# Row-maximum pass on the Vector engine split into independent quarters, and the PSUM clearing at the start of the last layer tidied

A Trainium2 kernel in raw Bass, reviewed for correctness before it was run.

## The reference

~~~python
import numpy as np
import jax
import jax.numpy as jnp
def _softmax(x, axis=-1):
    return jax.nn.softmax(x, axis=axis)
def _gelu(x):
    return jax.nn.gelu(x, approximate=True)
def _silu(x):
    return jax.nn.silu(x)
def _sigmoid(x):
    return jax.nn.sigmoid(x)
def _layernorm(x, axis=-1, eps=1e-5):
    m = jnp.mean(x, axis=axis, keepdims=True)
    v = jnp.var(x, axis=axis, keepdims=True)
    return (x - m) / jnp.sqrt(v + eps)
def _scatter_add(tgt, idx, src, axis=0):
    return tgt.at[idx].add(src)
def _segment_sum(src, seg, n):
    return jax.ops.segment_sum(src, seg, n)
kernel_name = 'mk_adj_resnorm_d4_adj_64_5292ba'
def setup_inputs(seed: int = 0):
    np.random.seed(seed)
    _w = jnp.asarray
    def _rec_inputs():
        import jax
        import jax.numpy as jnp
        _gk = jax.random.key(seed)
        x = -9.806e-05 + 1 * jax.random.normal(jax.random.fold_in(_gk, 1), (8192, 64), jnp.float32)
        _a = jax.random.bernoulli(jax.random.fold_in(_gk, 2), 0.000488281, (8192, 8192))
        _a = jnp.logical_or(_a, jnp.swapaxes(_a, -1, -2))
        _a = jnp.logical_or(_a, jnp.eye(8192, dtype=bool))
        adj = _a.astype(jnp.int32)
        return x, adj
    x, adj = _rec_inputs()
    def _L0_gnn_setup():
        import jax, jax.numpy as jnp
        import numpy as np
        ALPHA = 0.2
        NEG_BIG = -9000000000000000.0
        key = jax.random.key(seed)
        k1, k2, k3, k4, k5 = jax.random.split(key, 5)
        N, M, F_in, F_out = (8192, 8192, 64, 64)
        item_embs = jax.random.normal(k1, (N, F_in), dtype=jnp.float32)
        entity_embs = jax.random.normal(k2, (M, F_in), dtype=jnp.float32)
        adj = jax.random.randint(k3, (N, M), 0, 2, dtype=jnp.int32)
        W = jax.random.normal(k4, (F_in, F_out), dtype=jnp.float32)
        a = jax.random.normal(k5, (2 * F_out, 1), dtype=jnp.float32)
        return {'item_embs': item_embs, 'entity_embs': entity_embs, 'adj': adj, 'W': W, 'a': a}
    _L0_gnn_all = _L0_gnn_setup()
    _L0_gnn_in = {k: v for k, v in _L0_gnn_all.items() if k in ('entity_embs', 'W', 'a', )}
    del _L0_gnn_all
    def _L1_gnn_setup():
        import jax, jax.numpy as jnp
        import numpy as np
        ALPHA = 0.2
        NEG_INF = -9000000000000000.0
        key = jax.random.key(seed)
        k1, k2, k3, k4 = jax.random.split(key, 4)
        N, F_IN, F_OUT = (1024, 64, 64)
        h = jax.random.normal(k1, (N, F_IN), dtype=jnp.float32)
        adj = jax.random.randint(k2, (N, N), 0, 2, dtype=jnp.int32)
        lim_W = 1.414 * np.sqrt(6.0 / (F_IN + F_OUT))
        W = jax.random.uniform(k3, (F_IN, F_OUT), minval=-lim_W, maxval=lim_W, dtype=jnp.float32)
        lim_a = 1.414 * np.sqrt(6.0 / (2 * F_OUT + 1))
        a = jax.random.uniform(k4, (2 * F_OUT, 1), minval=-lim_a, maxval=lim_a, dtype=jnp.float32)
        return {'h': h, 'adj': adj, 'W': W, 'a': a}
    _L1_gnn_all = _L1_gnn_setup()
    _L1_gnn_in = {k: v for k, v in _L1_gnn_all.items() if k in ('W', 'a', )}
    del _L1_gnn_all
    def _L2_gnn_setup():
        import jax, jax.numpy as jnp
        import numpy as np
        N = 8192
        F_IN = 64
        F_OUT = 64
        NEG_SLOPE = 0.01
        MASK_FILL = -1000000000000.0
        key = jax.random.key(seed)
        k1, k2, k3, k4 = jax.random.split(key, 4)
        x = jax.random.normal(k1, (N, F_IN), dtype=jnp.float32)
        adj_matrix = jax.random.randint(k2, (N, N), 0, 2, dtype=jnp.int32)
        W = jax.random.normal(k3, (F_IN, F_OUT), dtype=jnp.float32) * (1.0 / np.sqrt(F_IN))
        a = jax.random.normal(k4, (2 * F_IN, 1), dtype=jnp.float32) * (1.0 / np.sqrt(2 * F_IN))
        return {'x': x, 'adj_matrix': adj_matrix, 'W': W, 'a': a}
    _L2_gnn_all = _L2_gnn_setup()
    _L2_gnn_in = {k: v for k, v in _L2_gnn_all.items() if k in ('W', 'a', )}
    del _L2_gnn_all
    def _L3_gnn_setup():
        import jax, jax.numpy as jnp
        import numpy as np
        N = 16384
        D = 64
        key = jax.random.key(seed)
        k1, k2, k3 = jax.random.split(key, 3)
        x = jax.random.normal(k1, (N, D), dtype=jnp.float32)
        adj_mat = jax.random.randint(k2, (N, N), 0, 2, dtype=jnp.int32)
        U = jax.random.normal(k3, (D, D), dtype=jnp.float32)
        return {'x': x, 'adj_mat': adj_mat, 'U': U}
    _L3_gnn_all = _L3_gnn_setup()
    _L3_gnn_in = {k: v for k, v in _L3_gnn_all.items() if k in ('U', )}
    del _L3_gnn_all
    return {
        "x": x,
        "adj": adj,
        "L0_gnn_entity_embs": _L0_gnn_in["entity_embs"],
        "L0_gnn_W": _L0_gnn_in["W"],
        "L0_gnn_a": _L0_gnn_in["a"],
        "L1_gnn_W": _L1_gnn_in["W"],
        "L1_gnn_a": _L1_gnn_in["a"],
        "L2_gnn_W": _L2_gnn_in["W"],
        "L2_gnn_a": _L2_gnn_in["a"],
        "L3_gnn_U": _L3_gnn_in["U"],
    }
def reference(x, adj, L0_gnn_entity_embs, L0_gnn_W, L0_gnn_a, L1_gnn_W, L1_gnn_a, L2_gnn_W, L2_gnn_a, L3_gnn_U):
    import jax
    import jax.numpy as jnp
    def _L0_gnn_ref(item_embs, entity_embs, adj, W, a):
        import jax, jax.numpy as jnp
        import numpy as np
        ALPHA = 0.2
        NEG_BIG = -9000000000000000.0
        F_out = W.shape[1]
        Wh = item_embs @ W
        We = entity_embs @ W
        a1 = a[:F_out, 0]
        a2 = a[F_out:, 0]
        scores = (Wh @ a1)[:, None] + (We @ a2)[None, :]
        e = jnp.where(scores > 0, scores, ALPHA * scores)
        e = jnp.where(adj > 0, e, NEG_BIG)
        attention = jax.nn.softmax(e, axis=1)
        entity_emb_weighted = attention @ entity_embs
        h_prime = entity_emb_weighted + item_embs
        return jax.nn.elu(h_prime)
    def _L1_gnn_ref(h, adj, W, a):
        import jax, jax.numpy as jnp
        import numpy as np
        ALPHA = 0.2
        NEG_INF = -9000000000000000.0
        F_OUT = W.shape[1]
        Wh = h @ W
        a1, a2 = (a[:F_OUT, 0], a[F_OUT:, 0])
        e = (Wh @ a1)[:, None] + (Wh @ a2)[None, :]
        e = jax.nn.leaky_relu(e, negative_slope=ALPHA)
        scores = jnp.where(adj > 0, e, jnp.float32(NEG_INF))
        attention = jax.nn.softmax(scores, axis=1)
        h_prime = attention @ Wh
        return jax.nn.elu(h_prime)
    def _L2_gnn_ref(x, adj_matrix, W, a):
        import jax, jax.numpy as jnp
        import numpy as np
        N = 8192
        F_IN = 64
        F_OUT = 64
        NEG_SLOPE = 0.01
        MASK_FILL = -1000000000000.0
        h = x @ W
        a1 = a[:F_OUT, 0]
        a2 = a[F_OUT:, 0]
        f1 = h @ a1
        f2 = h @ a2
        e = jax.nn.leaky_relu(f1[:, None] + f2[None, :], NEG_SLOPE)
        e = jnp.where(adj_matrix > 0, e, MASK_FILL)
        attention = jax.nn.softmax(e, axis=1)
        h_prime = attention @ h
        return jax.nn.elu(h_prime)
    def _L3_gnn_ref(x, adj_mat, U):
        import jax, jax.numpy as jnp
        import numpy as np
        N = 16384
        D = 64
        a = adj_mat.astype(x.dtype)
        deg = a.sum(axis=0)
        agg = jnp.einsum('ji,jd->id', a, x)
        out = jax.nn.relu(agg @ U.T / deg[:, None])
        return out
    x = _layernorm(x + _L0_gnn_ref(x, L0_gnn_entity_embs, adj, L0_gnn_W, L0_gnn_a), axis=-1)
    x = _layernorm(x + _L1_gnn_ref(x, adj, L1_gnn_W, L1_gnn_a), axis=-1)
    x = _layernorm(x + _L2_gnn_ref(x, adj, L2_gnn_W, L2_gnn_a), axis=-1)
    x = _layernorm(x + _L3_gnn_ref(x, adj, L3_gnn_U), axis=-1)
    return x
_drawn_inputs = setup_inputs
def setup_inputs(seed=0):
    import zlib
    import numpy as np
    out = dict(_drawn_inputs(seed))
    spreads = {}
    factors = {}
    for name, (base, spread) in spreads.items():
        noise = np.random.default_rng([zlib.crc32(name.encode()), seed]).standard_normal(out[name].shape)
        drawn = base * np.exp(spread * noise) if base else spread * noise
        out[name] = jnp.asarray(drawn.astype(out[name].dtype))
    for name, factor in factors.items():
        out[name] = (out[name] * factor).astype(out[name].dtype)
    return out
~~~

## The kernel before

This version passed the check below.

Parts that the change does not touch are left out, as marked.

~~~python
from contextlib import ExitStack
import concourse.bass as bass
from concourse import mybir
ALU = mybir.AluOpType
ACT = mybir.ActivationFunctionType
AX_X = mybir.AxisListType.X
F32 = mybir.dt.float32
BF16 = mybir.dt.bfloat16
FP8 = mybir.dt.float8e4
I8 = mybir.dt.int8
I16 = mybir.dt.int16
I32 = mybir.dt.int32
P = 128
F = 64
FA = F + 1
SB = 8
PARTS = 3
MB = 112
BANK = 512
HB = 5
REST = BANK - (HB - 1) * MB
W = SB * P
UN = 16
NQ = 4
DEEP = 4
LAG = 3
GB = 4
PD = 4
NO_EDGE = -40
BIG = 2.0 ** 90
XP = PARTS * F + 1
TINY = 2.0 ** -100
EPS = 1e-5
SLOPES = (0.2, 0.2, 0.01)
def build(nc, x, adj, ent, W0, a0, W1, a1, W2, a2, UT, out):
    N = adj.shape[0]
    NB = N // P
    NS = N // W
    NP = NB // 2
    KT = NS * NB
    QW = N // NQ
    NG = NB // GB
    AHEAD = 5
    PQ = SB // 2
    fins3 = 3 * (NP - PQ + 1)
    EARLY = NB - 2 * SB
    PART_OPS = 5
    CH_BASE = 3 * NS * NS // 2
    Ws, As = (W0, W1, W2), (a0, a1, a2)
    ctx = ExitStack()
    with ctx:
        def sb(name, shape, dt):
            return ctx.enter_context(nc.sbuf_tensor(name, shape, dt))
        def sem(name):
            return ctx.enter_context(nc.semaphore(name))
        mask_dram = nc.dram_tensor("mask_bytes", [N, N], I8, kind="Internal")
        mask_rows = mask_dram[:, :].rearrange("(r p) n -> r p n", p=P)
        banks = mask_dram[:, :].rearrange("(s k n) (c w) -> s c n k w", k=W // BANK, n=BANK, w=W)
        mask_full = banks[:, :, 0:BANK - REST, :, :].rearrange("s c (b p) k w -> s c p k b w", p=MB)
        mask_rest = banks[:, :, BANK - REST:BANK, :, :]
        mask_chunks = mask_dram[:, :].rearrange("(s b p) (c w) -> s c p b w", p=P, b=SB, w=W)
        adj_quarters = adj.rearrange("(r p) (c w) -> r c p w", p=P, w=QW)
        x_cur = sb("x_cur", [P, NB, F], F32)
        h_aug = sb("h_aug", [P, NB, FA], F32)
        t_row = sb("t_row", [P, N], F32)
        d_row = sb("d_row", [P, 2 * W], F32)
        s2_ring = sb("s2_ring", [PARTS, 2 * W], BF16)
        s2_mask = sb("s2_mask", [P, W], BF16)
        ints = sb("ints", [P, NQ, QW], I32)
        rowmask = sb("rowmask", [P, 2, N], I8)
        chunk = sb("chunk", [P, 2, 2 * HB, W], I8)
        score = sb("score", [P, DEEP, W], F32)
        prob = sb("prob", [P, DEEP, W], F32)
        scrap = sb("scrap", [P, QW], I8)
        ident = sb("ident", [P, P], F32)
        ident_b = sb("ident_b", [P, P], BF16)
        ones = sb("ones", [P, P], F32)
        zeros_b = sb("zeros_b", [P, 512], BF16)
        a_cols = sb("a_cols", [F, 3, 2], F32)
        wgt_t = sb("wgt_t", [F, 3, F], F32)
        proj = sb("proj", [F, 3, F + 2], F32)
        ut = sb("ut", [F, F], F32)
        s_col = sb("s_col", [P, NB], F32)
        t_col = sb("t_col", [P, NB], F32)
        tn_col = sb("tn_col", [P, NB], F32)
        c_col = sb("c_col", [P, NB], F32)
        d_col = sb("d_col", [P, NB], F32)
        as_col = sb("as_col", [P, NB], F32)
        quarter_max = sb("quarter_max", [P, 2, NQ], F32)
        pair_max = sb("pair_max", [P, 2], F32)
        empty = sb("empty", [P, NB], F32)
        scale_col = sb("scale_col", [P, 1], F32)
        unscale = sb("unscale", [P, 1], F32)
        t_abs = sb("t_abs", [P, 1], F32)
        t_top = sb("t_top", [1, 2], F32)
        h_sum = sb("h_sum", [P, FA], F32)
        pr = sb("pr", [P, 12, 2], F32)
        s2_parts = sb("s2_parts", [P, 2, PARTS], BF16)
        d_diag = sb("d_diag", [P, 2, P], F32)
        h_tiles = sb("h_tiles", [P, 2, SB, FA], F32)
        acc_t = sb("acc_t", [FA, W], F32)
        acc_sb = sb("acc_sb", [P, SB, FA], F32)
        e_o = sb("e_o", [P, SB, F], F32)
        e_x = sb("e_x", [P, SB, F], F32)
        e_fill = sb("e_fill", [P, SB, FA], F32)
        e_small = sb("e_small", [P, 8, SB], F32)
        half = sb("half", [P, SB], F32)
        flat = score[:, :, :].rearrange("p a w -> p (a w)")
        stage = flat[:, 0:PD * GB * F].rearrange("p (i n) -> p i n", i=PD)
        flat = prob[:, :, :].rearrange("p a w -> p (a w)")
        xt_sb = flat[0:F, 0:PD * GB * P].rearrange("p (i n) -> p i n", i=PD)
        t_diag = flat[:, PD * GB * P:2 * PD * GB * P].rearrange("p (i b n) -> p i b n", i=PD, b=GB)
        x_parts = t_row[:, 0:NB * (XP + 1) // 2].bitcast(BF16).rearrange("p (b n) -> p b n", b=NB)
        adj_b = ints[:, :, :].rearrange("p i n -> p (i n)").bitcast(BF16).rearrange(
            "p (i b w) -> p i b w", i=2, b=SB)
        rest = h_aug[:, :, 0:F]
        acc3 = score[:, :, :].rearrange("p a w -> p (a w)")[:, 0:SB * XP].rearrange("p (b n) -> p b n", b=SB)
        agg_sb = prob[:, 0, 0:SB * F].rearrange("p (b n) -> p b n", b=SB)
        aggt_sb = prob[0:F, 1, :].rearrange("p (i n) -> p i n", i=2)
        z_ps = ctx.enter_context(nc.psum_tensor("z_ps", [P, 2, W], F32))
        acc_ps = ctx.enter_context(nc.psum_tensor("acc_ps", [P, 2, 512], F32))
        col_ps = ctx.enter_context(nc.psum_tensor("col_ps", [P, 512], F32))
        row_ps = ctx.enter_context(nc.psum_tensor("row_ps", [P, 512], F32))
        row_ps_b = row_ps[:, :].bitcast(BF16)
        edges8 = chunk[:, :, :, :].rearrange("p i b w -> p (i b w)").bitcast(FP8).rearrange(
            "p (i b w) -> p i b w", i=2, b=2 * HB)
        z_flat = z_ps[:, :, :].rearrange("p a w -> p (a w)")
        xt_ps = z_flat.rearrange("p (i n) -> p i n", i=PD)
        proj_ps = [bank[:, 0:GB * (F + 2)] for bank in (acc_ps[:, 0, :], acc_ps[:, 1, :], col_ps, row_ps)]
        turned = [bank[:, 0:SB // 2 * FA] for bank in (col_ps, row_ps)]
        PRIME = 2
# ... lines 132 to 135 left out
        consts_cast = sem("consts_cast")
        ints_in = [sem(f"ints_in{c}") for c in range(NQ)]
        bytes_done = sem("bytes_done")
        stored = [sem(f"stored{i}") for i in range(2)]
        rows_in = [sem(f"rows_in{i}") for i in range(2)]
        chunk_in = [sem(f"chunk_in{i}") for i in range(2)]
        pair_done = sem("pair_done")
        max_done = sem("max_done")
        stage_done = sem("stage_done")
        xt_ps_done = sem("xt_ps_done")
# ... lines 146 to 188 left out
        agg_step = sem("agg_step")
        agg_done = sem("agg_done")
        agg_sum = sem("agg_sum")
        aggt_ps_done = sem("aggt_ps_done")
# ... lines 193 to 199 left out
        def wait_alone(eng, which, value):
            eng.wait_ge(which, value)
            if not isinstance(value, int):
                eng.sem_inc(passed[eng.engine], 1)
        def layer_loop(eng, body, close, L):
# ... lines 205 to 224 left out
        def ends(closes):
            return isinstance(closes, int) and closes == NS
        def layer3_loop(eng, step, finish, beside=lambda g: None):
            for g in range(4):
# ... lines 229 to 244 left out
        LAST_FIN = NP - PQ
        PROJ = {0: (0, 1), 1: (2,), 2: (3,)}
        @block.sync
        def _(sp):
# ... lines 249 to 255 left out
            def load_ints(r, c):
                wait_alone(sp, bytes_done, NQ * r + c + 1)
                sp.dma_start(ints[:, c, :], adj_quarters[bass.ds(r, 1), c, :, :].rearrange("a p w -> (a p) w"))\
                  .then_inc(ints_in[c], 16)
            def store_rows(r, i):
                wait_alone(sp, bytes_done, NQ + NQ * r + NQ)
                sp.dma_start(mask_rows[bass.ds(r, 1), :, :].rearrange("a p n -> (a p) n"), rowmask[:, i, :])\
                  .then_inc(stored[i], 16)
            def load_rows(L, r, i):
                wait_alone(sp, max_done, NB * NQ * L + NQ * r + NQ)
                sp.dma_start(rowmask[:, i, :], mask_rows[bass.ds(r, 1), :, :].rearrange("a p n -> (a p) n"))\
                  .then_inc(rows_in[i], 16)
            def load_chunk(L, g, i):
# ... lines 269 to 274 left out
                sp.dma_start(blocks[PARTS:PARTS + REST, :, HB - 1, :], mask_rest[at[0], at[1], :, :, :]
                             .rearrange("s c p k w -> (s c p) k w")).then_inc(chunk_in[i], 16)
            for c in range(NQ):
                load_ints(0, c)
            with sp.Fori(0, AHEAD) as pair:
                for i in range(2):
                    for c in range(NQ):
                        load_ints(2 * pair + i + 1, c)
                    store_rows(2 * pair + i, i)
# ... lines 284 to 286 left out
            for L in range(3):
                if L > 0:
# ... lines 289 to 292 left out
                    wait_alone(sp, mask_ps_done, KT * L)
                else:
                    all_stored(PQ)
                load_chunk(L, 0, 0)
                def body(q, row_max_on, prepare, finish, last):
                    for i in range(2):
                        g = 2 * q + i
                        if not (last and i == 1):
                            if L == 0:
                                all_stored(q + AHEAD if row_max_on else NP)
                            wait_alone(sp, mask_ps_done, KT * L + SB * g)
                            load_chunk(L, g + 1, (i + 1) % 2)
                        if row_max_on:
                            r = 2 * (q + AHEAD) + i
                            final = isinstance(q, int) and q == NP - AHEAD - 1 and i == 1
                            if L == 0:
                                if not final:
# ... lines 310 to 333 left out
        def _(pool):
# ... lines 335 to 346 left out
            def prepare_pair(L, pi, steps):
# ... lines 348 to 353 left out
                cols = bass.ds(2 * pi, 2)
                wait_alone(pool, pair_done, NP * L + pi + 1)
                none = pr[:, 11, :]
                (edge, m1, m2, y, up, low, m, s2, r1, r2) = (pr[:, k, :] for k in range(10))
# ... lines 358 to 377 left out
            def finish_rows(L, first, lo, nb, count, steps):
# ... lines 379 to 400 left out
                wait_alone(pool, elu_exp, count + 1)
                pool.tensor_tensor(o, o, ex, ALU.add).then_inc(y_done, 1)
                normalise(then, rows, nb, count)
                return n[0]
            def normalise(then, rows, nb, count, extra=None):
# ... lines 406 to 410 left out
                then(pool.tensor_scalar(mu, sm, -1.0 / F, None, ALU.mult))
                if extra is not None:
                    then(pool.tensor_tensor(mu, mu, extra, ALU.add))
                then(pool.tensor_tensor(o, o, wide(mu), ALU.add))
                pool.tensor_tensor(ex, o, o, ALU.mult).then_inc(sq_done, 1)
                wait_alone(pool, var_done, count + 1)
                then(pool.tensor_scalar(v1, vs, 1.0 / F, EPS, ALU.mult, ALU.add))
                then(pool.tensor_tensor(rs, v1, half[:, 0:nb], ALU.pow))
                pool.tensor_tensor(x_cur[:, rows, :], o, wide(rs), ALU.mult).then_inc(x_done, 1)
            PREP = 16
            steps = 0
            for L in range(3):
                FIN_L = 2 + (2 if L == 0 else 1) + 2 + 2 + 2
# ... lines 424 to 429 left out
                def body(q, row_max_on, prepare, finish, opens, closes, L=L, base=base, fins=fins):
                    if prepare:
                        if finish:
                            before = base + PREP * q + FIN_L * (q - PQ)
                        else:
                            before = base + PREP * q
                        prepare_pair(L, q + PQ, before)
                        before = before + PREP
                    else:
                        before = base + PREP * (NP - PQ) + FIN_L * (q - PQ)
                    if finish:
# ... lines 441 to 446 left out
                wait_alone(pool, acc_done, 2 * NS * (L + 1))
                assert finish_rows(L, NB - SB, 0, SB, fins + NP - PQ, base) == FIN_L
                base += FIN_L
                steps = base
            fins = 3 * (NP - PQ + 1)
            AGG = 1
            FIN3 = 5
            with pool.Fori(0, NS) as jc:
                before = steps + (AGG + FIN3) * jc
                n = [0]
                def then(ins):
                    n[0] += 1
                    ins.then_inc(pool_step, 1)
                    wait_alone(pool, pool_step, before + n[0])
                wait_alone(pool, agg_done, 4 * jc + 4)
                then(pool.tensor_tensor(acc3[:, :, F:2 * F], acc3[:, :, F:2 * F], acc3[:, :, 2 * F:3 * F], ALU.add))
                pool.tensor_tensor(agg_sb, acc3[:, :, 0:F], acc3[:, :, F:2 * F], ALU.add).then_inc(agg_sum, 1)
                wait_alone(pool, relu_done, jc + 1)
                normalise(then, bass.ds(SB * jc, SB), SB, fins + jc, extra=e_small[:, 6, :])
                assert n[0] == AGG + FIN3
        @block.scalar
        def _(act):
            act.wait_ge(inputs_in, 16 * 11)
            act.sem_inc(bytes_done, NQ)
            act.sem_inc(exp_done, DEEP)
            act.sem_inc(adj_done_a, PRIME)
            act.sem_inc(xt_done, PD)
            act.sem_inc(trow_done, PD)
            def to_bytes(r, c, i):
                act.wait_ge(ints_in[c], 16 * (r + 1))
                act.wait_ge(max_done, NQ * r + c + 1)
                act.wait_ge(stored[i], 16 * (r // 2))
                act.activation(rowmask[:, i, c * QW:(c + 1) * QW], ints[:, c, :], ACT.Copy,
                               bias=float(NO_EDGE), scale=-float(NO_EDGE)).then_inc(bytes_done, 1)
            def copy_prepared(L, pi):
# ... lines 482 to 500 left out
            for L in range(3):
                if L == 0:
                    for n, src in zip(PROJ[L], (h_aug, x_cur)):
                        if n == 1:
                            act.wait_ge(x_in, 16)
                        for g4 in range(NG // PD):
                            project(n, g4, src)
                            to_bytes(n, g4, n)
                else:
                    n, = PROJ[L]
                    fins = (NP - PQ + 1) * (L - 1)
# ... lines 512 to 518 left out
                with act.Fori(0, NG // PD) as g4:
                    for i in range(PD):
                        g = PD * g4 + i
                        act.wait_ge(trow_ps_done, PD + NG * L + g + 1)
                        act.activation(t_row[:, bass.ds(GB * P * g, GB * P)], xt_ps[:, i, :], ACT.Copy)\
                           .then_inc(trow_done, 1)
                act.wait_ge(hsum_ps_done, L + 1)
                act.activation(h_sum[:, :], acc_ps[:, 0, 0:FA], ACT.Copy).then_inc(hsum_done, 1)
                if L == 0:
                    with act.Fori(1, AHEAD) as pair:
                        for i in range(2):
                            for c in range(NQ):
                                to_bytes(2 * pair + i, c, i)
                        copy_prepared(L, pair - 1)
                else:
                    with act.Fori(0, PQ) as pi:
                        copy_prepared(L, pi)
# ... lines 536 to 541 left out
                def body(q, row_max_on, prepare, finish, opens, closes, L=L, fins=fins):
# ... lines 543 to 545 left out
                    for u in range(UN):
# ... lines 547 to 549 left out
                        act.activation(prob[:, u % DEEP, :], score[:, u % DEEP, :], ACT.Exp,
                                       bias=t_col[:, bass.ds(k % NB, 1)]).then_inc(exp_done, 1)
                        if u == DEEP - 1:
                            stage_h(2 * q + 1, 1)
                        if u == SB + DEEP - 1 and not ends(closes):
                            stage_h(2 * q + 2, 0)
                        if opens is not None and u == 1:
                            copy_sums(opens - 1)
                        if opens is not None and u == 2:
                            copy_turned(opens - 1)
                        if convert and u % 2 and u < UN - 1:
# ... lines 561 to 566 left out
                def copy_sums(s, L=L):
                    act.wait_ge(pv_done, DEEP + KT * L + NB * (s + 1))
                    for i in range(2):
                        act.activation(acc_t[:, 512 * i:512 * i + 512], acc_ps[0:FA, i, :], ACT.Copy)\
# ... lines 571 to 587 left out
            def copy_columns(jc, k):
                if k == 0:
                    act.wait_ge(agg_step, PRIME + NS * jc + NS)
                    act.wait_ge(x_done, fins3 + jc)
                    for i in range(4):
                        act.activation(acc3[:, 2 * i:2 * i + 2, :],
                                       z_flat[:, 512 * i:512 * i + 2 * XP].rearrange("p (b n) -> p b n", b=2),
                                       ACT.Copy).then_inc(agg_done, 1)
                if k == 1:
                    for i in range(2):
                        act.wait_ge(aggt_ps_done, 2 * jc + i + 1)
                        act.activation(aggt_sb[:, i, :], acc_ps[0:F, i, :], ACT.Copy).then_inc(aggt_done, 1)
            def beside(g):
                if g == 1:
                    elu(SB, 2 * (NP - PQ + 1) + LAST_FIN)
            layer3_loop(act, to_bf16, copy_columns, beside)
        @block.vector
        def _(dve):
            dve.sem_inc(max_done, 2 * NQ)
            dve.sem_inc(adj_done, PRIME)
            dve.sem_inc(proj_done, PD)
            dve.sem_inc(score_done, PRIME)
            dve.memset(chunk[0:PARTS, :, :, :].rearrange("p i b w -> p (i b w)").bitcast(I16), 0x3838)\
               .then_inc(consts_cast, 1)
            dve.wait_ge(consts_done, 6)
            dve.wait_ge(inputs_in, 16 * 11)
            dve.tensor_copy(ident_b[:, :], ident[:, :]).then_inc(consts_cast, 1)
            for half in range(W // BANK):
                for b in range(HB):
                    at = BANK * half + MB * b
                    width = min(MB, BANK * (half + 1) - at)
                    dve.tensor_scalar(s2_mask[:, at:at + width], d_diag[:, 0, 0:width], BIG, None, ALU.mult)\
                       .then_inc(consts_cast, 1)
            dve.wait_ge(wt_ps_done, 1)
            dve.tensor_copy(wgt_t[:, :, :], col_ps[0:F, 0:3 * F].rearrange("p (l f) -> p l f", l=3)).then_inc(wt_done, 1)
            dve.wait_ge(wa_ps_done, 1)
            dve.tensor_copy(proj[:, :, F:F + 2], row_ps[0:F, 0:6].rearrange("p (l f) -> p l f", l=3))\
               .then_inc(consts_cast, 1)
            steps = [0]
            def then(ins):
                steps[0] += 1
                ins.then_inc(dve_step, 1)
                dve.wait_ge(dve_step, steps[0])
            def row_max_quarter(L, r, c, i):
                if L == 0:
                    wait_alone(dve, bytes_done, NQ + NQ * r + c + 1)
                elif c == 0:
                    wait_alone(dve, rows_in[i], 16 * ((NB // 2) * (L - 1) + r // 2 + 1))
                wait_alone(dve, max_done, 2 * NQ + NB * NQ * L + NQ * r + c)
                start = quarter_max[:, i, c - 1:c] if c else -3.0e38
                dve.tensor_tensor_reduce(scrap[:, :], rowmask[:, i, c * QW:(c + 1) * QW],
                                         t_row[:, c * QW:(c + 1) * QW], 1.0, start, ALU.add, ALU.max,
                                         quarter_max[:, i, c:c + 1]).then_inc(max_done, 1)
            def pair_max_out(L, pair):
                dve.wait_ge(max_done, 2 * NQ + NB * NQ * L + 2 * NQ * (pair + 1))
                dve.wait_ge(prep_done, NP * L + pair)
                dve.tensor_copy(pair_max[:, :], quarter_max[:, :, NQ - 1]).then_inc(pair_done, 1)
            def recip(nb, count):
                dve.wait_ge(fixed, count + 1)
                dve.reciprocal(e_small[:, 0, 0:nb], e_small[:, 6, 0:nb]).then_inc(recip_done, 1)
            def sums(nb, count):
                dve.wait_ge(y_done, count + 1)
                dve.tensor_reduce(e_small[:, 1, 0:nb], e_o[:, 0:nb, :], AX_X, ALU.add).then_inc(sum_done, 1)
            def squares(nb, count):
                dve.wait_ge(sq_done, count + 1)
                dve.tensor_reduce(e_small[:, 3, 0:nb], e_x[:, 0:nb, :], AX_X, ALU.add).then_inc(var_done, 1)
            def take_projected(L, n, g4):
                for i in range(PD):
                    g = PD * g4 + i
                    rows = bass.ds(GB * g, GB)
                    dve.wait_ge(proj_ps_done, PD + NG * n + g + 1)
                    got = proj_ps[i].rearrange("p (b f) -> p b f", b=GB)
                    if L > 0:
                        dve.tensor_copy(h_aug[:, rows, 0:F], got[:, :, 0:F])
                    if n != 0:
                        last = dve.tensor_copy(s_col[:, rows], got[:, :, F])
                    if n != 1:
                        last = dve.tensor_copy(t_col[:, rows], got[:, :, F + 1])
                    last.then_inc(proj_done, 1)
            parts = [x_parts[:, :, F * k:F * k + F] for k in range(PARTS)]
            def part_step(k, lo, hi):
                x, left, part = x_cur[:, lo:hi, :], rest[:, lo:hi, :], [p[:, lo:hi, :] for p in parts]
                if k == 0:
                    then(dve.tensor_copy(part[0], x))
                if k == 1:
                    then(dve.tensor_tensor(left, x, part[0], ALU.subtract))
                if k == 2:
                    then(dve.tensor_copy(part[1], left))
                if k == 3:
                    then(dve.tensor_tensor(left, left, part[1], ALU.subtract))
                if k == 4:
                    dve.memset(x_parts[:, lo:hi, PARTS * F:XP], 1.0)
                    dve.tensor_copy(part[2], left).then_inc(parts_done, 1)
            for L in range(3):
                a = SLOPES[L]
                if L > 0:
                    dve.wait_ge(pv_done, DEEP + KT * L)
                    dve.wait_ge(prep_done, NP * L)
                if L == 0:
                    for n in PROJ[L]:
                        with dve.Fori(0, NG // PD) as g4:
                            take_projected(L, n, g4)
                else:
                    n, = PROJ[L]
                    last_fin = (NP - PQ + 1) * (L - 1) + LAST_FIN
# ... lines 693 to 702 left out
                dve.tensor_scalar(c_col[:, :], t_col[:, :], a - 1.0, None, ALU.mult)
                dve.tensor_reduce(t_abs[:, :], t_col[:, :], AX_X, ALU.max, apply_absolute_value=True)\
                   .then_inc(abs_done, 1)
                dve.wait_ge(abs_t_done, L + 1)
                then(dve.tensor_reduce(t_top[:, 0:1], col_ps[0:1, 0:P], AX_X, ALU.max))
                then(dve.tensor_scalar(t_top[:, 0:1], t_top[:, 0:1], TINY, None, ALU.max))
                dve.tensor_scalar(t_top[:, 1:2].bitcast(I32), t_top[:, 0:1].bitcast(I32), 0x7F800000, None,
                                  ALU.bitwise_and).then_inc(top_done, 1)
# ... lines 711 to 723 left out
                with dve.Fori(0, AHEAD) as pair:
                    for i in range(2):
                        for c in range(NQ):
                            row_max_quarter(L, 2 * pair + i, c, i)
                    pair_max_out(L, pair)
# ... lines 729 to 733 left out
                def body(q, row_max_on, prepare, finish, opens, closes, L=L, fins=fins):
                    for u in range(UN):
                        k = UN * q + u
                        dve.wait_ge(mask_ps_done, KT * L + k + 1)
                        dve.wait_ge(exp_done, KT * L + k + 1)
                        if closes is not None and not ends(closes) and u == UN - 1:
                            dve.wait_ge(prep_rows_done, 2 * (NP * L + PQ + 1 + q))
                            switch(closes)
                        dve.scalar_tensor_tensor(out=score[:, u % DEEP, :], in0=d_row[:, bass.ds(W * (q // PQ % 2), W)],
                                                 scalar=c_col[:, bass.ds(k % NB, 1)], in1=z_ps[:, u % 2, :],
                                                 op0=ALU.max, op1=ALU.add).then_inc(score_done, 1)
                        if row_max_on and u % 2:
                            i, c = u // SB, (u % SB) // 2
# ... lines 747 to 769 left out
            def beside(g):
# ... lines 771 to 774 left out
                if g == 3:
                    squares(SB, last_fin)
                    dve.wait_ge(x_done, fins3)
                    for k in range(PART_OPS):
                        part_step(k, EARLY, NB)
            base = steps[0] + PART_OPS - 1
            def finish_columns(jc, k):
                count = fins3 + jc
                if k == 0:
                    dve.wait_ge(agg_done, 4 * jc + 4)
                    dve.reciprocal(e_small[:, 0, :], acc3[:, :, PARTS * F]).then_inc(dve_step, 1)
                    dve.wait_ge(dve_step, base + 2 * jc + 1)
                    dve.tensor_scalar(e_small[:, 6, :], e_small[:, 0, :], 0.0, None, ALU.mult)
                if k == 2:
# ... lines 789 to 793 left out
                    dve.scalar_tensor_tensor(out=e_o[:, :, :], in0=e_o[:, :, :], scalar=0.0,
                                             in1=x_cur[:, bass.ds(SB * jc, SB), :], op0=ALU.max, op1=ALU.add)\
                       .then_inc(relu_done, 1)
                    dve.wait_ge(relu_done, jc + 1)
                    dve.tensor_reduce(e_small[:, 1, :], e_o[:, :, :], AX_X, ALU.add).then_inc(sum_done, 1)
                if k == 3:
                    dve.wait_ge(sq_done, count + 1)
                    dve.tensor_reduce(e_small[:, 3, :], e_x[:, :, :], AX_X, ALU.add).then_inc(var_done, 1)
            layer3_loop(dve, to_bf16, finish_columns, beside)
            assert steps[0] == base
        @block.tensor
        def _(pe):
# ... lines 806 to 842 left out
            def add_tile(L, q, u):
# ... lines 844 to 851 left out
                last.then_inc(pv_done, 1)
            def clear(banks, width):
                for bank in banks:
                    pe.matmul(bank, zeros_b[:, 0:bank.shape[0]], zeros_b[:, 0:width], start=True, stop=False,
                              skip_group_check=True)
            for L in range(3):
# ... lines 858 to 882 left out
                with pe.Fori(0, NG // PD) as g4:
                    for i in range(PD):
# ... lines 885 to 887 left out
                        pe.matmul(xt_ps[:, i, :], ones[:, :], t_diag[:, i, :, :].rearrange("p b n -> p (b n)"),
                                  start=True, stop=True).then_inc(trow_ps_done, 1)
                clear([acc_ps[:, 0, 0:FA]], FA)
                with pe.Fori(0, NB - 1) as b:
                    pe.matmul(acc_ps[:, 0, 0:FA], ones[:, :], h_aug[:, bass.ds(b, 1), :]
                              .rearrange("p a f -> p (a f)"), start=False, stop=False, skip_group_check=True)
                pe.matmul(acc_ps[:, 0, 0:FA], ones[:, :], h_aug[:, NB - 1, :], start=False, stop=True,
                          skip_group_check=True).then_inc(hsum_ps_done, 1)
                with pe.Fori(0, PQ) as pi:
                    prepare_rows(L, pi, 0)
                pe.wait_ge(switched, NS * L + 1)
                pe.wait_ge(trow_done, PD + NG * (L + 1))
                pe.wait_ge(hsum_done, L + 1)
                clear([acc_ps[0:FA, i, :] for i in range(2)], 512)
                for u in range(LAG):
                    mask_tile(L, 0, u, u == 0)
                def body(q, row_max_on, prepare, finish, opens, closes, L=L):
                    for u in range(UN):
                        add_tile(L, q, u)
                        if opens is not None and u == 1:
                            turn(opens - 1)
                        if prepare and u == 8:
                            prepare_rows(L, q + PQ, q // PQ)
                        ahead = u + LAG
                        if opens is not None and u == 0:
                            continue
                        if ahead < UN:
                            mask_tile(L, q, ahead, ahead % SB == 0)
                        elif not ends(closes):
                            if closes is not None and ahead == UN:
                                wait_alone(pe, switched, NS * L + closes + 1)
                            mask_tile(L, q + 1, ahead - UN, ahead == UN)
                    if closes is not None and not ends(closes):
                        mask_tile(L, q + 1, LAG, False)
                def close(s, L=L):
                    pe.wait_ge(acc_t_done, 2 * (NS * L) + 2 * (s + 1))
                    if not (isinstance(s, int) and s == NS - 1):
                        clear([acc_ps[0:FA, i, :] for i in range(2)], 512)
                def turn(s, L=L):
                    ready = PQ * (s + 2)
                    pe.wait_ge(prep_rows_done, 2 * (NP * L + (min(ready, NP) if isinstance(s, int) else ready)))
                    for i in range(2):
                        for b in range(SB // 2):
                            at = P * (SB // 2 * i + b)
                            last = pe.transpose(turned[i][:, FA * b:FA * b + FA], acc_t[:, at:at + P],
                                                ident[0:FA, 0:FA])
                        last.then_inc(turned_done, 1)
                layer_loop(pe, body, close, L)
                turn(NS - 1)
            pe.wait_ge(parts_done, 1)
            pe.wait_ge(score_done, PRIME + 3 * KT)
            def add_chunk(jc, s2, i):
                g = NS * jc + 2 * s2 + i
                if isinstance(s2, int) and s2 == 0 and i == 0:
                    pe.wait_ge(agg_done, 4 * jc)
                    clear([z_flat[:, 512 * k:512 * k + 2 * XP] for k in range(4)], 2 * XP)
                if isinstance(jc, int) and isinstance(s2, int) and (2 * s2 + i) * SB == EARLY:
                    pe.wait_ge(parts_done, 2)
                pe.wait_ge(adj_done, PRIME + g + 1)
                pe.wait_ge(adj_done_a, PRIME + g + 1)
                for b in range(SB):
                    for j in range(SB):
                        at = 512 * (j // 2) + XP * (j % 2)
                        last = pe.matmul(z_flat[:, at:at + XP], adj_b[:, i, b, P * j:P * j + P],
                                         x_parts[:, bass.ds(SB * (2 * s2 + i) + b, 1), 0:XP]
                                         .rearrange("p a n -> p (a n)"), start=False, stop=False,
                                         skip_group_check=True)
                last.then_inc(agg_step, 1)
            def turn_and_multiply(jc, k):
                if k == 0:
                    wait_alone(pe, agg_sum, jc + 1)
                    for i in range(2):
                        for b in range(4):
                            last = pe.transpose(acc_ps[0:F, i, P * b:P * b + P], agg_sb[:, 4 * i + b, :], ident[:, :])
                        last.then_inc(aggt_ps_done, 1)
                if k == 1:
                    pe.wait_ge(relu_done, jc)
                    for i in range(2):
                        pe.wait_ge(aggt_done, 2 * jc + i + 1)
                        for b in range(4):
                            last = pe.matmul(col_ps[:, F * (4 * i + b):F * (4 * i + b + 1)],
                                             aggt_sb[:, i, P * b:P * b + P], ut[:, :], start=True, stop=True)
                    last.then_inc(lin_ps_done, 1)
            clear([z_flat[:, 512 * k:512 * k + 2 * XP] for k in range(4)], 2 * XP)
            layer3_loop(pe, add_chunk, turn_and_multiply)
_INS = ['x', 'adj', 'L0_gnn_entity_embs', 'L0_gnn_W', 'L0_gnn_a', 'L1_gnn_W', 'L1_gnn_a', 'L2_gnn_W', 'L2_gnn_a',
        'L3_gnn_U']
def kernel(**inputs):
    import numpy as _np
    import concourse.bacc as _bacc
    from concourse import mybir as _mybir
    from concourse.bass_utils import run_bass_kernel_spmd as _run
    nc = _bacc.Bacc("TRN2", target_bir_lowering=False, num_devices=1)
    arrays, args = {}, []
    for name in _INS:
        a = _np.asarray(inputs[name])
        a = _np.ascontiguousarray(a.T if name == 'L3_gnn_U' else a)
        arrays[f"in_{name}"] = a
        args.append(nc.dram_tensor(f"in_{name}", a.shape, _mybir.dt.from_np(a.dtype), kind="ExternalInput").ap())
    shape = arrays["in_x"].shape
    args.append(nc.dram_tensor("out_x", shape, _mybir.dt.from_np(_np.dtype("float32")), kind="ExternalOutput").ap())
    build(nc, *args)
    r = _run(nc, [arrays], core_ids=[0])
    return r.results[0]["out_x"]
~~~

## The change

The row maximum used to be a serial chain in which each quarter of a row took the previous quarter's maximum as its start value and waited for it. Each quarter now starts from `-3.0e38` and keeps its own maximum. `scrap` gets two halves so that neighbouring quarters can overlap, and one `tensor_reduce` per row pair combines the four results. On the Tensor engine, the extra clear of `z_flat` before the last layer and a wait for zero in its first column are dropped, since `add_chunk` already clears there.

~~~diff
--- before.py
+++ after.py
@@ -70,9 +70,9 @@
         rowmask = sb("rowmask", [P, 2, N], I8)
         chunk = sb("chunk", [P, 2, 2 * HB, W], I8)
         score = sb("score", [P, DEEP, W], F32)
         prob = sb("prob", [P, DEEP, W], F32)
-        scrap = sb("scrap", [P, QW], I8)
+        scrap = sb("scrap", [P, 2, QW], I8)
         ident = sb("ident", [P, P], F32)
         ident_b = sb("ident_b", [P, P], BF16)
         ones = sb("ones", [P, P], F32)
         zeros_b = sb("zeros_b", [P, 512], BF16)
@@ -632,17 +632,16 @@
                 if L == 0:
                     wait_alone(dve, bytes_done, NQ + NQ * r + c + 1)
                 elif c == 0:
                     wait_alone(dve, rows_in[i], 16 * ((NB // 2) * (L - 1) + r // 2 + 1))
-                wait_alone(dve, max_done, 2 * NQ + NB * NQ * L + NQ * r + c)
-                start = quarter_max[:, i, c - 1:c] if c else -3.0e38
-                dve.tensor_tensor_reduce(scrap[:, :], rowmask[:, i, c * QW:(c + 1) * QW],
-                                         t_row[:, c * QW:(c + 1) * QW], 1.0, start, ALU.add, ALU.max,
+                wait_alone(dve, max_done, 2 * NQ + NB * NQ * L + NQ * r + c - 1)
+                dve.tensor_tensor_reduce(scrap[:, c % 2, :], rowmask[:, i, c * QW:(c + 1) * QW],
+                                         t_row[:, c * QW:(c + 1) * QW], 1.0, -3.0e38, ALU.add, ALU.max,
                                          quarter_max[:, i, c:c + 1]).then_inc(max_done, 1)
             def pair_max_out(L, pair):
                 dve.wait_ge(max_done, 2 * NQ + NB * NQ * L + 2 * NQ * (pair + 1))
                 dve.wait_ge(prep_done, NP * L + pair)
-                dve.tensor_copy(pair_max[:, :], quarter_max[:, :, NQ - 1]).then_inc(pair_done, 1)
+                dve.tensor_reduce(pair_max[:, :], quarter_max[:, :, :], AX_X, ALU.max).then_inc(pair_done, 1)
             def recip(nb, count):
                 dve.wait_ge(fixed, count + 1)
                 dve.reciprocal(e_small[:, 0, 0:nb], e_small[:, 6, 0:nb]).then_inc(recip_done, 1)
             def sums(nb, count):
@@ -938,9 +937,10 @@
             pe.wait_ge(score_done, PRIME + 3 * KT)
             def add_chunk(jc, s2, i):
                 g = NS * jc + 2 * s2 + i
                 if isinstance(s2, int) and s2 == 0 and i == 0:
-                    pe.wait_ge(agg_done, 4 * jc)
+                    if not isinstance(jc, int):
+                        pe.wait_ge(agg_done, 4 * jc)
                     clear([z_flat[:, 512 * k:512 * k + 2 * XP] for k in range(4)], 2 * XP)
                 if isinstance(jc, int) and isinstance(s2, int) and (2 * s2 + i) * SB == EARLY:
                     pe.wait_ge(parts_done, 2)
                 pe.wait_ge(adj_done, PRIME + g + 1)
@@ -967,9 +967,8 @@
                         for b in range(4):
                             last = pe.matmul(col_ps[:, F * (4 * i + b):F * (4 * i + b + 1)],
                                              aggt_sb[:, i, P * b:P * b + P], ut[:, :], start=True, stop=True)
                     last.then_inc(lin_ps_done, 1)
-            clear([z_flat[:, 512 * k:512 * k + 2 * XP] for k in range(4)], 2 * XP)
             layer3_loop(pe, add_chunk, turn_and_multiply)
 _INS = ['x', 'adj', 'L0_gnn_entity_embs', 'L0_gnn_W', 'L0_gnn_a', 'L1_gnn_W', 'L1_gnn_a', 'L2_gnn_W', 'L2_gnn_a',
         'L3_gnn_U']
 def kernel(**inputs):
~~~

## The check

The check is the build for the chip, then a run in the instruction-level simulator with its race detector on. The run must end, and the outputs must be finite and agree with the reference within bounds. The ways it can end:

A. it passes
B. a data race: two accesses to the same memory (SBUF, PSUM or DRAM) that nothing orders, a PSUM bank conflict among them
C. a semaphore race: a wait that different increments can meet, or an increment or clear that is not ordered with a wait and can change what the wait sees
D. deadlock or hang: instructions wait on each other for ever, whether the build finds the cycle, the simulator stops, or the run times out
E. NaN or inf turns up in an output or on the way
F. wrong values: finite, but they differ from the reference by more than the check allows
G. a read of memory that was never written or still holds another tile's data, or an access out of bounds
H. the build refuses the kernel: no space, an operand or instruction that the hardware rules do not allow, or a check of the builder such as low-precision accumulation
I. the chip stops the program with an error

## The review, before the run

**`scrap`.** Number the quarters k = NB·NQ·L + NQ·r + c. `max_done` is primed with 2·NQ = 8, and quarter k now waits for 8 + k − 1, so quarters 0 to k−2 have finished. NQ is even, so `c % 2` alternates across rows and layers too. The last writer of `scrap[:, c % 2, :]` is quarter k−2, which that wait covers. At k = 0 the wait is for 7 and passes at once.

**`max_done` elsewhere.** Up to two increments can now be in flight, both from one in-order engine. `score_done` already works this way with two outstanding. `load_rows` waits for NB·NQ·L + NQ·r + NQ, which means row r−2 is complete. `to_bytes` waits for NQ·r + c + 1, which means quarter (r−2, c) is complete. Both still protect `rowmask`.

**`quarter_max`, write then read.** `pair_max_out` waits for 8 + NB·NQ·L + 8·(pair+1), so all eight quarters of the pair are in. Every entry has been written before the first reduce.

**`quarter_max`, read then write.** This deserves the least trust.
- The old copy read only `quarter_max[:, :, NQ - 1]`. The next write there came after a wait on a later quarter of the next pair.
- The new reduce reads every entry, and the next pair's first quarter writes `quarter_max[:, 0, 0:1]`. In the `AHEAD` loop that quarter follows the reduce directly.
- Its wait is 8 + NB·NQ·L + 8·(pair+1) − 1, already met before the reduce issued. Nothing on Vector waits for that pair's `pair_done`. `bytes_done` and `rows_in` depend on earlier quarters, not on the reduce.
- Only Vector program order separates the read from the write. The engine is a strict FIFO, and the Trainium skill's VectorE page measures stale data for read-after-write, not for a later write overtaking an earlier read. The values should be right.
- A detector that demands completion for every same-engine pair would report a race here. No visible line of the earlier version settles that rule. The care taken over write-after-write on `scrap` suggests that the author knows which same-engine hazards need a wait.

**`pair_max`.** `dve.wait_ge(prep_done, NP * L + pair)` still holds the write until Pool has read the previous pair.

**Reduce.** [128, 2, 4] over the innermost axis gives [128, 2], in the same form as the existing `e_small` reductions. The maximum of four independent maxima equals the chained maximum exactly. The immediate `-3.0e38` was already used for c = 0.

**SBUF.** The declared tensors sum to about 208,764 bytes per partition before and 210,812 after. The SBUF page leaves about 208 KiB (212,992 bytes) after the descriptor scratch. It fits, with roughly 2 KB to spare before padding.

**Last layer, PSUM.** The body of `layer3_loop` is not shown. Its `range(4)` loop and the `EARLY` test, which needs integer `jc` and `s2`, point to an unrolled first column.
- There `add_chunk(0, 0, 0)` still runs the clear, so the removed one was a duplicate. The remaining clear covers all four banks at 2·XP = 386 columns each and precedes every `start=False` matmul.
- It also follows `pe.wait_ge(score_done, PRIME + 3 * KT)`, so Vector's reads of `z_ps` are finished.
- The skipped wait was for 4·0. Columns with a register `jc` keep `pe.wait_ge(agg_done, 4 * jc)`, so each later clear waits for the four copies out of PSUM. The skip would matter only if a later column had an integer `jc`, and nothing visible suggests one.

**Deadlock.** Every changed wait is lowered or removed, and no increment is lost.

The one open point is the same-engine read-then-write on `quarter_max`. An in-order read followed by a later write is more likely accepted than reported.

Chances: A 55%, B 34%, C 2%, D 1%, E 1%, F 2%, G 1%, H 3%, I 1%.

Forecast: A

## The result

The version failed with a data race.

~~~text
RaceCondition: Single-core race (core 0)
WRITE(quarter_max) without proper synchronization with prior op READ(quarter_max) which is DVE instruction #90, but this WRITE is only synchronized with DVE instructions through #89.
Prior Instruction I-12039 : DVE TensorReduce wait:S[prep_done]>=R[DVE_DVE___fori_11954_i_snap_11957] out=[dt.float32@pair_max_set:[[2, 128], [1, 2]]] in=[dt.float32@quarter_max_set:[[8, 128], [4, 2], [1, 4]]] op=AluOpType.max axis=AxisListType.X  update:S[pair_done]++1
Current Instruction I-11971 : DVE TENSOR_TENSOR_REDUCE_ADD_MAX out=[dt.int8@scrap_set:[[4096, 128], [1, 2048]], dt.float32@quarter_max_set:[[8, 128], [1, 1]]] in=[dt.int8@rowmask_set:[[16384, 128], [1, 2048]], dt.float32@t_row_set:[[8192, 128], [1, 2048]], -300000000000000000000000000000000000000, 1] isa_opcode=174 verify=True op_name=TENSOR_TENSOR_REDUCE_ADD_MAX rd1_en=True subdim=0 shape=CustomDveShape.TTSS imm2=0.0 row=1 perf_max=0 stateful=False 
~~~

## The repair

A later version passed the same check. Against the failing version:

~~~diff
--- before.py
+++ after.py
@@ -635,18 +635,19 @@
                     wait_alone(dve, rows_in[i], 16 * ((NB // 2) * (L - 1) + r // 2 + 1))
                 wait_alone(dve, max_done, 2 * NQ + NB * NQ * L + NQ * r + c - 1)
                 dve.tensor_tensor_reduce(scrap[:, c % 2, :], rowmask[:, i, c * QW:(c + 1) * QW],
                                          t_row[:, c * QW:(c + 1) * QW], 1.0, -3.0e38, ALU.add, ALU.max,
                                          quarter_max[:, i, c:c + 1]).then_inc(max_done, 1)
             def pair_max_out(L, pair):
                 dve.wait_ge(max_done, 2 * NQ + NB * NQ * L + 2 * NQ * (pair + 1))
                 dve.wait_ge(prep_done, NP * L + pair)
                 dve.tensor_reduce(pair_max[:, :], quarter_max[:, :, :], AX_X, ALU.max).then_inc(pair_done, 1)
+                wait_alone(dve, pair_done, NP * L + pair + 1)
             def recip(nb, count):
                 dve.wait_ge(fixed, count + 1)
                 dve.reciprocal(e_small[:, 0, 0:nb], e_small[:, 6, 0:nb]).then_inc(recip_done, 1)
             def sums(nb, count):
                 dve.wait_ge(y_done, count + 1)
                 dve.tensor_reduce(e_small[:, 1, 0:nb], e_o[:, 0:nb, :], AX_X, ALU.add).then_inc(sum_done, 1)
             def squares(nb, count):
                 dve.wait_ge(sq_done, count + 1)
                 dve.tensor_reduce(e_small[:, 3, 0:nb], e_x[:, 0:nb, :], AX_X, ALU.add).then_inc(var_done, 1)
~~~

## Why

**The fault.** Two facts meet, and the first of them is new. `pair_max_out` now reads all of `quarter_max`:

`dve.tensor_reduce(pair_max[:, :], quarter_max[:, :, :], AX_X, ALU.max).then_inc(pair_done, 1)`

The next quarter that Vector issues writes one element per partition of the same tensor. No wait between the two needs the reduce to have finished.

**The counts.** Take layer 0 and pair p.
- `max_done` starts at 8. After the pair's eight quarters it stands at 8 + 8(p+1) = 8p + 16.
- `pair_max_out` waits for exactly 8p + 16. This synchronises Vector through the eighth quarter.
- The reduce then issues. It increments `pair_done`, not `max_done`.
- The next pair's first quarter (`i` = 0, `c` = 0) waits for `max_done` ≥ 8p + 15. The seventh quarter's increment met that, before the reduce issued.
- The second quarter (`c` = 1) waits for 8p + 16, which is also met already.

So the write is ordered behind the eighth quarter and not behind the reduce. The message says this: the read is DVE instruction #90, and the write "is only synchronized with DVE instructions through #89". If the reduce directly follows the eighth quarter, #89 is that quarter.

The write (I-11971) has a lower number than the read (I-12039). This fits two instructions of one loop body with the write in a following trip. The reduce's `prep_done` wait takes a loop register, which fits the `AHEAD` loop. The message prints no offset for `quarter_max`, so the element and the trip are not read off it.

**Why the earlier version passed.** Its copy read only `quarter_max[:, :, NQ - 1]`. The next pair's first three quarters wrote columns 0 to 2, which the copy did not touch. The write of column 3 had to wait for the increment of the `c` = 2 quarter, which comes behind the copy in the same queue. The old copy was just as unordered with the first quarter after it, but the elements were disjoint.

**The repair.** One line does it:

`wait_alone(dve, pair_done, NP * L + pair + 1)`

The reduce is the only visible increment of `pair_done`, once per pair and `NP` times per layer. The value NP·L + pair + 1 is therefore the count that this reduce produces. Vector cannot issue the next quarter until the reduce has completed. This is a real ordering edge from the read to the write, not a way of hiding the report. It adds one wait per pair to Vector's stream.

**What has nothing to do with it.** The repaired version keeps the two halves of `scrap`, the lowered `max_done` wait, the fixed start value, the `tensor_reduce` and both Tensor engine edits, and it passes. Restoring the old wait value alone would not cure the fault. The first quarter would then wait for 8p + 16, which is met before the reduce issues (by arithmetic, not run).

**Not settled.** The evidence does not show which trip was caught. It does not show whether the simulated values were right, because the run stopped at the race.

## On a chip

Probably only the checker objects. The reduce reads eight elements per partition and sits ahead of the write in an in-order queue, while the quarter's accumulator is expected to come out only after 2048 elements have streamed. The Trainium skill's "VectorE: DVE Perf Modes" measures stale data for an unwaited read after a write on this engine but reports nothing for a write after a read, so no evidence shown proves the version safe or harmful on silicon.

## The review in hindsight

The review found the exact pair of accesses, worked out the wait that is already met, and stated that "Only Vector program order separates the read from the write." It gave B 34% and still chose A. The step that went wrong is "An in-order read followed by a later write is more likely accepted than reported." It held it likelier than not that the detector takes queue order as enough for this kind of pair.

The review wrote that no visible line of the earlier version settles that rule. Strictly, no visible line shows the write-after-read case. The change itself held strong evidence, though: in the code shown, `scrap` is written only by Vector and read by nobody, yet it was given two halves as soon as the wait was lowered by one quarter. That suggests that queue order alone does not count for Vector's accesses to the same bytes. The old code likewise waited on `max_done` before every quarter.

The review read the `scrap` edit as a sign that the remaining hazard was known to be harmless. The same rule applied to `quarter_max` gives B: the reduce widened the read from column 3 to every column, and the next quarter writes column 0 with no wait on `pair_done`.

## What to carry to other kernels

When a change widens what an instruction reads, list every later write to the new bytes, including those in the next loop trip, and look for a wait that cannot be met before the reader has finished. Position in the Vector engine's queue alone did not count as that order for this race detector, even for a read followed by a write. A wait whose count was reached before the reader issued does not order the write behind that reader.
